# First full raw-semaphore version of the modulated linear layer plus expert-choice FFN kernel

A Trainium2 kernel in raw Bass, reviewed for correctness before it was run.

## The reference

~~~python
import numpy as np
import jax
import jax.numpy as jnp
def _softmax(x, axis=-1):
    return jax.nn.softmax(x, axis=axis)
def _gelu(x):
    return jax.nn.gelu(x, approximate=True)
def _silu(x):
    return jax.nn.silu(x)
def _sigmoid(x):
    return jax.nn.sigmoid(x)
def _layernorm(x, axis=-1, eps=1e-05):
    m = jnp.mean(x, axis=axis, keepdims=True)
    v = jnp.var(x, axis=axis, keepdims=True)
    return (x - m) / jnp.sqrt(v + eps)
def _scatter_add(tgt, idx, src, axis=0):
    return tgt.at[idx].add(src)
def _segment_sum(src, seg, n):
    return jax.ops.segment_sum(src, seg, n)
kernel_name = 'mk_adaln_ffn_d1_seqx_r2_54912a'
def setup_inputs(seed: int=0):
    np.random.seed(seed)
    _w = jnp.asarray
    def _rec_inputs():
        import jax
        import jax.numpy as jnp
        _rk = jax.random.key(seed)
        x = -7.109e-05 + 0.9999 * jax.random.normal(jax.random.fold_in(_rk, 1), (8, 512, 512), jnp.float32)
        _lenS = 512 - jax.random.randint(jax.random.fold_in(_rk, 7), (8,), 0, max(1, 512 // 4) + 1, jnp.int32)
        _lenS2 = 512 - jax.random.randint(jax.random.fold_in(_rk, 8), (8,), 0, max(1, 512 // 4) + 1, jnp.int32)
        cond_512 = 0.0061147 + 1.02565 * jax.random.normal(jax.random.fold_in(_rk, 11), (8, 256), jnp.float32)
        return (x, cond_512)
    x, cond_512 = _rec_inputs()
    def _L0_cond_setup():
        import jax, jax.numpy as jnp
        import numpy as np
        W_DIM = 256
        CLAMP = 256.0
        key = jax.random.key(seed)
        ks = jax.random.split(key, 6)
        B, L, C = (8, 4096, 512)
        return {'x': jax.random.normal(ks[0], (B, L, C), dtype=jnp.float32), 'w': jax.random.normal(ks[1], (B, W_DIM), dtype=jnp.float32), 'weight': jax.random.normal(ks[2], (C, C), dtype=jnp.float32), 'bias': jax.random.normal(ks[3], (C,), dtype=jnp.float32), 'affine_w': jax.random.normal(ks[4], (C, W_DIM), dtype=jnp.float32), 'affine_b': jnp.ones((C,), dtype=jnp.float32)}
    _L0_cond_all = _L0_cond_setup()
    _L0_cond_in = {k: v for k, v in _L0_cond_all.items() if k in ('weight', 'bias', 'affine_w', 'affine_b')}
    del _L0_cond_all
    def _L0_ffn_setup():
        import jax, jax.numpy as jnp
        import numpy as np
        from math import ceil
        CAPACITY_FACTOR = 2.0
        MIN_CAPACITY = 4
        key = jax.random.key(seed)
        ks = jax.random.split(key, 4)
        B, S, D, Di, E = (4, 1024, 512, 2048, 8)
        x = jax.random.normal(ks[0], (B, S, D), dtype=jnp.float32)
        Wr = jax.random.normal(ks[1], (D, E), dtype=jnp.float32) * D ** (-0.5)
        W1 = jax.random.normal(ks[2], (E, D, Di), dtype=jnp.float32) * D ** (-0.5)
        b1 = jnp.zeros((E, Di), dtype=jnp.float32)
        W2 = jax.random.normal(ks[3], (E, Di, D), dtype=jnp.float32) * Di ** (-0.5)
        b2 = jnp.zeros((E, D), dtype=jnp.float32)
        return {'x': x, 'Wr': Wr, 'W1': W1, 'b1': b1, 'W2': W2, 'b2': b2}
    _L0_ffn_all = _L0_ffn_setup()
    _L0_ffn_in = {k: v for k, v in _L0_ffn_all.items() if k in ('Wr', 'W1', 'b1', 'W2', 'b2')}
    del _L0_ffn_all
    return {'x': x, 'cond_512': cond_512, 'L0_cond_weight': _L0_cond_in['weight'], 'L0_cond_bias': _L0_cond_in['bias'], 'L0_cond_affine_w': _L0_cond_in['affine_w'], 'L0_cond_affine_b': _L0_cond_in['affine_b'], 'L0_ffn_Wr': _L0_ffn_in['Wr'], 'L0_ffn_W1': _L0_ffn_in['W1'], 'L0_ffn_b1': _L0_ffn_in['b1'], 'L0_ffn_W2': _L0_ffn_in['W2'], 'L0_ffn_b2': _L0_ffn_in['b2']}
def reference(x, cond_512, L0_cond_weight, L0_cond_bias, L0_cond_affine_w, L0_cond_affine_b, L0_ffn_Wr, L0_ffn_W1, L0_ffn_b1, L0_ffn_W2, L0_ffn_b2):
    import jax
    import jax.numpy as jnp
    def _L0_cond_ref(x, w, weight, bias, affine_w, affine_b):
        import jax, jax.numpy as jnp
        import numpy as np
        W_DIM = 256
        CLAMP = 256.0
        B, L, C = x.shape
        gain = 1.0 / np.sqrt(W_DIM).astype(np.float32)
        styles = w @ (affine_w * gain).T + affine_b
        ws = weight[None, :, :] * styles[:, None, :]
        dcoefs = jax.lax.rsqrt(jnp.sum(ws * ws, axis=2) + 1e-08)
        xm = x * styles[:, None, :]
        y = jnp.einsum('blc,oc->blo', xm, weight)
        y = y * dcoefs[:, None, :]
        y = jnp.clip(y + bias, -CLAMP, CLAMP)
        return y
    def _L0_ffn_ref(x, Wr, W1, b1, W2, b2):
        import jax, jax.numpy as jnp
        import numpy as np
        from math import ceil
        CAPACITY_FACTOR = 2.0
        MIN_CAPACITY = 4
        B, S, D = x.shape
        E = Wr.shape[1]
        N = B * S
        k = max(MIN_CAPACITY, ceil(N * CAPACITY_FACTOR / E))
        xt = x.reshape(N, D)
        scores = jax.nn.softmax(xt @ Wr, axis=-1)
        G, idx = jax.lax.top_k(scores.T, k)
        X_in = xt[idx]
        h = jax.nn.gelu(jnp.einsum('ekd,edh->ekh', X_in, W1) + b1[:, None, :], approximate=False)
        X_e = jnp.einsum('ekh,ehd->ekd', h, W2) + b2[:, None, :]
        contrib = (G[..., None] * X_e).reshape(E * k, D)
        out = jnp.zeros((N, D), dtype=x.dtype).at[idx.reshape(-1)].add(contrib)
        return out.reshape(B, S, D)
    x = x + _L0_ffn_ref(_L0_cond_ref(x, cond_512, L0_cond_weight, L0_cond_bias, L0_cond_affine_w, L0_cond_affine_b), L0_ffn_Wr, L0_ffn_W1, L0_ffn_b1, L0_ffn_W2, L0_ffn_b2)
    return x
_drawn_inputs = setup_inputs
def setup_inputs(seed=0):
    import zlib
    import numpy as np
    out = dict(_drawn_inputs(seed))
    spreads = {'L0_cond_affine_b': (1.0, 0.2), 'L0_ffn_b1': (0.0, 0.272), 'L0_ffn_b2': (0.0, 0.1)}
    factors = {}
    for name, (base, spread) in spreads.items():
        noise = np.random.default_rng([zlib.crc32(name.encode()), seed]).standard_normal(out[name].shape)
        drawn = base * np.exp(spread * noise) if base else spread * noise
        out[name] = jnp.asarray(drawn.astype(out[name].dtype))
    for name, factor in factors.items():
        out[name] = (out[name] * factor).astype(out[name].dtype)
    return out
~~~

## The kernel

A first version; none has passed the check yet.

The kernel computes the style-modulated projection, routes 4096 tokens to eight experts by exact top-1024 selection, and runs each expert's GELU FFN with a gated scatter-add onto x. Large matmuls use a three-pass float32r high/low split to approach fp32 accuracy. Selection is a 30-step bitwise threshold search followed by prefix ranks and one-hot matmuls that yield index and gate lists. One 64 KiB buffer `R` serves first as scratch and then as the expert weight store. Hand-written semaphores overlap the five engines.

~~~python
import concourse.bass as bass
from concourse import mybir
from contextlib import ExitStack
def adaln_moe_kernel(nc, xT, x, condT, WT, biasT, affWT, affbT, WrT, W1, b1T, W2, b2, out):
    f32 = mybir.dt.float32
    f32r = mybir.dt.float32r
    bf16 = mybir.dt.bfloat16
    i32 = mybir.dt.int32
    u32 = mybir.dt.uint32
    ALU = mybir.AluOpType
    ACT = mybir.ActivationFunctionType
    AX = mybir.AxisListType
    NB = 8
    NT = 32
    E = 8
    K = 1024
    NU = 2 * E
    NJ = 16
    NBLK = NU * NJ
    CLAMP = 256.0
    y_d = nc.dram_tensor("y_rows", (NT * 128, 512), f32, kind="Internal").ap()
    ctx = ExitStack()
    with ctx:
        def sb(name, shape, dt):
            return ctx.enter_context(nc.sbuf_tensor(name, shape, dt))
        def pb(name):
            return ctx.enter_context(nc.psum_tensor(name, [128, 512], f32))
        def sem(name):
            return ctx.enter_context(nc.semaphore(name))
        R = sb("Rraw", [128, NJ, 1024], f32)
        W1S = sb("W1S", [128, 3, 2, 512], f32r)
        W2S = sb("W2S", [128, 3, 2, 512], f32r)
        XT = sb("XT", [128, 2, 2, 4, 512], f32r)
        HS = sb("HS", [128, 3, 2, 512], f32r)
        HF = sb("HF", [128, 2, 512], f32)
        XR = sb("XR", [128, 4, 512], f32)
        OB = sb("OB", [128, 4, 512], f32)
        B2 = sb("B2", [128, 2, 512], f32)
        OH = sb("OH", [128, 2, 8, 128], bf16)
        RH = sb("RH", [128, 5, NT, 8], bf16)
        V = sb("V", [128, 5, NT, 8], bf16)
        HM = sb("HM", [128, NT, 8], bf16)
        S = sb("S", [128, NT, E], f32)
        S2 = sb("S2", [128, 256], f32)
        slo = sb("slo", [128, NT, E], i32)
        shi = sb("shi", [128, NT, E], i32)
        ident = sb("ident", [128, 128], f32)
        io128 = sb("io128", [128, 128], f32)
        BO = sb("BO", [128, 128], bf16)
        TRI = sb("TRI", [128, 128], bf16)
        b1 = sb("b1", [128, E * NJ], f32)
        idx = sb("idx", [128, E, 8], u32)
        G = sb("G", [128, E, 8], f32)
        IM = sb("IM", [128, 40], f32)
        idf = sb("idf", [128, 8], f32)
        gs = sb("gs", [128, 8], f32)
        cand = sb("cand", [128, 1], i32)
        mbit = sb("mbit", [128, 1], i32)
        cnt = sb("cnt", [128, 1], bf16)
        r1 = sb("r1", [128, 4], bf16)
        r2 = sb("r2", [128, 4], bf16)
        r3 = sb("r3", [128, 4], bf16)
        offs = sb("offs", [128, 4], f32)
        affb = sb("affb", [128, 4], f32)
        biasc = sb("biasc", [128, 4], f32)
        wr = sb("wr", [128, 4, E], f32)
        cT = sb("cT", [128, 2, NB], f32)
        sty = sb("sty", [128, 4, NB], f32)
        sty2 = sb("sty2", [128, 4, NB], f32)
        dv = sb("dv", [128, 4, NB], f32)
        dsq = sb("dsq", [128, 4, NB], f32)
        dr = sb("dr", [128, 4, NB], f32)
        de = sb("de", [128, 4, NB], f32)
        dco = sb("dco", [128, 4, NB], f32)
        mx = sb("mx", [128, 4], f32)
        lg = sb("lg", [128, 4, E], f32)
        ex = sb("ex", [128, 4, E], f32)
        sm = sb("sm", [128, 4], f32)
        rs = sb("rs", [128, 4], f32)
        def slot2(s):
            return R[:, s:s + 2, :].rearrange("p s n -> p (s n)").rearrange("p (c n) -> p c n", c=4)
        XB = [slot2(14), slot2(12)]
        YT = [slot2(10), slot2(8)]
        WTraw = slot2(6)
        WSQ = slot2(4)
        AWT = R[:, 2, :].rearrange("p (k n) -> p k n", k=2)
        sg = R[:, 3, 0:256]
        se = R[:, 3, 256:512]
        mg = R[:, 3, 512:768]
        me = R[:, 3, 768:1024]
        sa = R[:, 4, 0:256]
        sbq = R[:, 4, 256:512]
        junk = R[:, 4, 512:768]
        sr = R[:, 5, 0:256]
        sr2 = R[:, 5, 256:512]
        sli = sb("sli", [128, NT * E], i32)
        Jt = sb("Jt", [128, 128], i32)
        Jm = sb("Jm", [128, 128], i32)
        BB = [pb(f"BB{i}") for i in range(4)]
        AB = [pb(f"AB{i}") for i in range(2)]
        TB = pb("TB")
        IB = pb("IB")
        def wt(hl, c):
            return W1S[:, c, hl, :] if c < 3 else W2S[:, 0, hl, :]
        def asf(ap):
            return ap.bitcast(f32)
        s_c = {n: sem(f"s_c_{n}") for n in ("aff", "small", "wt", "bias", "b1")}
        s_x = [sem(f"s_x{i}") for i in range(2)]
        s_id = sem("s_id")
        s_cst = sem("s_cst")
        s_sp = sem("s_sp")
        s_sty = sem("s_sty")
        s_wsq = sem("s_wsq")
        s_dp = sem("s_dp")
        s_dvv = sem("s_dvv")
        s_dsq = sem("s_dsq")
        s_dco = sem("s_dco")
        s_wth = sem("s_wth")
        s_wtl = sem("s_wtl")
        s_xmh = sem("s_xmh")
        s_xml = sem("s_xml")
        s_cp = sem("s_cp")
        s_ce = sem("s_ce")
        s_cl = sem("s_cl")
        s_rt = sem("s_rt")
        s_lg = sem("s_lg")
        s_ex = sem("s_ex")
        s_S = sem("s_S")
        s_yt = sem("s_yt")
        s_yra = sem("s_yra")
        s_yrv = sem("s_yrv")
        s_yd = [sem(f"s_yd{i}") for i in range(4)]
        s_o0 = sem("s_o0")
        s_s2t = sem("s_s2t")
        s_s2 = sem("s_s2")
        s_cnt = sem("s_cnt")
        s_pc = sem("s_pc")
        s_rr = sem("s_rr")
        s_off = sem("s_off")
        s_slot = sem("s_slot")
        s_slt = sem("s_slt")
        s_sli = sem("s_sli")
        s_V = sem("s_V")
        s_free = sem("s_free")
        s_v = sem("s_v")
        s_p = sem("s_p")
        s_R = sem("s_R")
        s_oh = sem("s_oh")
        s_im = sem("s_im")
        s_imc = sem("s_imc")
        s_idx = sem("s_idx")
        s_raw = [sem(f"s_raw{j}") for j in range(NJ)]
        s_w1h = sem("s_w1h")
        s_w1l = sem("s_w1l")
        s_w2h = sem("s_w2h")
        s_w2l = sem("s_w2l")
        s_A = sem("s_A")
        s_B = sem("s_B")
        s_Bt = sem("s_Bt")
        s_g = sem("s_g")
        s_hl = sem("s_hl")
        s_ev = sem("s_ev")
        s_ob = sem("s_ob")
        s_sc = sem("s_sc")
        s_gat = [sem(f"s_gat{i}") for i in range(4)]
        s_T = sem("s_T")
        s_xh = sem("s_xh")
        s_xl = sem("s_xl")
        s_b2 = [sem(f"s_b2{i}") for i in range(2)]
        block = ctx.enter_context(nc.Block())
        @block.sync
        def _(eng):
            eng.dma_start(AWT, affWT).then_inc(s_c["aff"], 16)
            eng.dma_start(cT[:, :, :], condT).then_inc(s_c["aff"], 16)
            eng.dma_start(affb[:, :], affbT).then_inc(s_c["aff"], 16)
            eng.dma_start(WTraw, WT).then_inc(s_c["wt"], 16)
            eng.dma_start(XB[0], xT[0]).then_inc(s_x[0], 16)
            eng.dma_start(XB[1], xT[1]).then_inc(s_x[1], 16)
            eng.dma_start(biasc[:, :], biasT).then_inc(s_c["bias"], 16)
            eng.dma_start(wr[:, :, :], WrT).then_inc(s_c["small"], 16)
            eng.dma_start(b1[:, :], b1T).then_inc(s_c["b1"], 16)
            def load_w(e, j):
                eng.dma_start(R[:, j, 0:512], W1[e, j]).then_inc(s_raw[j], 16)
                eng.dma_start(R[:, j, 512:1024], W2[e, j]).then_inc(s_raw[j], 16)
            def load_b2(e):
                eng.dma_start(B2[:, e % 2, :], b2[e:e + 1, :].partition_broadcast(128)
                              if False else b2[e:e + 1, :].broadcast_to([128, 512])).then_inc(s_b2[e % 2], 16)
            load_w(0, 0)
            load_w(0, 1)
            load_b2(0)
            load_b2(1)
            def store_rows(b):
                for t in range(4 * b, 4 * b + 4):
                    if t % 2 == 0:
                        eng.wait_ge(s_yra, t // 2 + 1)
                    else:
                        eng.wait_ge(s_yrv, t // 2 + 1)
                    eng.dma_start(y_d[128 * t:128 * t + 128, :], OB[:, t % 4, :]).then_inc(s_yd[t % 4], 16)
            for b in range(2, NB):
                eng.wait_ge(s_xmh, 4 * (b - 1))
                eng.wait_ge(s_xml, 4 * (b - 1))
                eng.dma_start(XB[b % 2], xT[b]).then_inc(s_x[b % 2], 16)
                if b >= 3:
                    store_rows(b - 3)
            for b in range(NB - 3, NB):
                store_rows(b)
            eng.wait_ge(s_yt, NT)
            eng.wait_ge(s_rt, NB)
            eng.wait_ge(s_wth, 4)
            eng.wait_ge(s_wtl, 4)
            for j in list(range(6, NJ)) + [2]:
                load_w(0, j)
            eng.wait_ge(s_free, 1)
            for j in range(3, 6):
                load_w(0, j)
            for e in range(1, E):
                for j in range(NJ):
                    eng.wait_ge(s_w2h, 32 * (e - 1) + 16 + j + 1)
                    eng.wait_ge(s_w2l, 32 * (e - 1) + 16 + j + 1)
                    load_w(e, j)
                    if e >= 2 and j == 4:
                        eng.wait_ge(s_ev, 8 * (e - 1))
                        load_b2(e)
            for i in range(4):
                eng.wait_ge(s_yd[i], 16 * 8)
            eng.wait_ge(s_sc, 64 * NU)
        @block.gpsimd
        def _(eng):
            eng.memset(ident[:, :], 0.0).then_inc(s_p, 1)
            eng.wait_ge(s_p, 1)
            eng.affine_select(out=ident[:, :], in_=ident[:, :], compare_op=ALU.not_equal, fill=1.0,
                              base=0, pattern=[[-1, 128]], channel_multiplier=1).then_inc(s_id, 1)
            eng.iota(io128[:, :], pattern=[[1, 128]], base=0, channel_multiplier=0,
                     allow_small_or_imprecise_dtypes=True).then_inc(s_cst, 1)
            eng.iota(Jt[:, :], pattern=[[1, 128]], base=128, channel_multiplier=-1).then_inc(s_cst, 1)
            eng.iota(V[:, 0, :, :], pattern=[[0, 256]], base=0, channel_multiplier=1,
                     allow_small_or_imprecise_dtypes=True).then_inc(s_cst, 1)
            eng.iota(V[:, 1, :, :], pattern=[[1, NT], [0, 8]], base=0, channel_multiplier=0,
                     allow_small_or_imprecise_dtypes=True).then_inc(s_cst, 1)
            eng.wait_ge(s_xmh, 4 * (NB - 1))
            eng.dma_start(out.rearrange("(a b) d -> a (b d)", a=512), x.rearrange("(a b) d -> a (b d)", a=512)).then_inc(s_o0, 16)
            Sf = S[:, :, :].rearrange("p t e -> p (t e)")
            Vf = [V[:, i, :, :].rearrange("p t e -> p (t e)") for i in range(5)]
            eng.wait_ge(s_S, NB)
            eng.wait_ge(s_wsq, 1)
            eng.wait_ge(s_dp, 1)
            eng.tensor_copy(Vf[2], Sf).then_inc(s_p, 1)
            eng.wait_ge(s_p, 2)
            eng.tensor_tensor(sr, Sf, Vf[2], ALU.subtract).then_inc(s_p, 1)
            eng.wait_ge(s_p, 3)
            eng.tensor_copy(Vf[3], sr).then_inc(s_p, 1)
            eng.wait_ge(s_p, 4)
            eng.tensor_tensor(sr2, sr, Vf[3], ALU.subtract).then_inc(s_p, 1)
            eng.wait_ge(s_p, 5)
            eng.tensor_copy(Vf[4], sr2).then_inc(s_V, 1)
            def gather(u):
                eng.wait_ge(s_idx, u // 2 + 1)
                for t in range(4):
                    c = 4 * (u % 2) + t
                    if u:
                        eng.wait_ge(s_T, 4 * (u - 1) + t + 1)
                    eng.indirect_dma_start(
                        XR[:, t, :], None, y_d[:, :],
                        bass.IndirectOffsetOnAxis(idx[:, u // 2, c:c + 1], 0),
                        bounds_check=NT * 128 - 1, oob_is_err=True).then_inc(s_gat[t], 16)
            def scatter(u):
                if u == 0:
                    eng.wait_ge(s_o0, 16)
                else:
                    eng.wait_ge(s_sc, 64 * u)
                for t in range(4):
                    c = 4 * (u % 2) + t
                    eng.wait_ge(s_ob, 4 * u + t + 1)
                    eng.indirect_dma_start(
                        out[:, :], bass.IndirectOffsetOnAxis(idx[:, u // 2, c:c + 1], 0),
                        OB[:, t, :], None,
                        bounds_check=NT * 128 - 1, oob_is_err=True,
                        compute_op=ALU.add).then_inc(s_sc, 16)
            for i in range(4):
                eng.wait_ge(s_yd[i], 16 * 8)
            gather(0)
            gather(1)
            for u in range(NU):
                scatter(u)
                if u + 2 < NU:
                    gather(u + 2)
        @block.scalar
        def _(eng):
            eng.wait_ge(s_c["wt"], 16)
            eng.activation(WSQ, WTraw, ACT.Square).then_inc(s_wsq, 1)
            for c in range(4):
                eng.activation(wt(0, c), WTraw[:, c, :], ACT.Copy).then_inc(s_wth, 1)
            eng.wait_ge(s_sty, 1)
            def xm_hi(b):
                eng.wait_ge(s_x[b % 2], 16 * (b // 2 + 1))
                if b >= 2:
                    eng.wait_ge(s_cp, 4 * (b - 1))
                for c in range(4):
                    eng.activation(XT[:, b % 2, 0, c, :], XB[b % 2][:, c, :], ACT.Copy,
                                   scale=sty[:, c, b:b + 1]).then_inc(s_xmh, 1)
            def row_evac(t):
                eng.wait_ge(s_yt, t + 1)
                if t >= 4:
                    eng.wait_ge(s_yd[t % 4], 16 * (t // 4))
                eng.activation(OB[:, t % 4, :], TB[:, :], ACT.Copy).then_inc(s_yra, 1)
            xm_hi(0)
            xm_hi(1)
            eng.wait_ge(s_dvv, 1)
            eng.activation(dsq[:, :, :], dv[:, :, :], ACT.Sqrt).then_inc(s_dsq, 1)
            eng.wait_ge(s_dco, 1)
            eng.wait_ge(s_c["bias"], 16)
            for b in range(NB + 1):
                if b < NB:
                    for o in range(4):
                        eng.wait_ge(s_cp, 4 * b + o + 1)
                        if b >= 2:
                            eng.wait_ge(s_rt, b - 1)
                            eng.wait_ge(s_yt, 4 * (b - 1))
                        eng.activation(YT[b % 2][:, o, :], BB[o][:, :], ACT.Identity,
                                       scale=dco[:, o, b:b + 1], bias=biasc[:, o:o + 1]).then_inc(s_ce, 1)
                    if b + 2 < NB:
                        xm_hi(b + 2)
                if b >= 1:
                    eng.wait_ge(s_lg, b)
                    eng.activation(ex[:, :, :], lg[:, :, :], ACT.Exp).then_inc(s_ex, 1)
                    row_evac(4 * (b - 1))
                    row_evac(4 * (b - 1) + 2)
            def w1_hi(i):
                j = i % NJ
                eng.wait_ge(s_raw[j], 32 * (i // 32 + 1))
                if i >= 3:
                    eng.wait_ge(s_A, i - 2)
                elif i < 3:
                    eng.wait_ge(s_cp, 4 * NB)
                eng.activation(W1S[:, i % 3, 0, :], R[:, j, 0:512], ACT.Copy).then_inc(s_w1h, 1)
            def w2_hi(i):
                j = i % NJ
                eng.wait_ge(s_raw[j], 32 * (i // 32 + 1))
                if i >= 3:
                    eng.wait_ge(s_B, i - 2)
                eng.activation(W2S[:, i % 3, 0, :], R[:, j, 512:1024], ACT.Copy).then_inc(s_w2h, 1)
            def x_hi(u, t):
                n = 4 * u + t
                eng.wait_ge(s_T, n + 1)
                eng.activation(XT[:, u % 2, 0, :, 128 * t:128 * t + 128],
                               TB[:, :].rearrange("p (c n) -> p c n", c=4), ACT.Copy).then_inc(s_xh, 1)
            w1_hi(0)
            w1_hi(1)
            for t in range(4):
                x_hi(0, t)
            for i in range(NBLK):
                if i + 2 < NBLK:
                    w1_hi(i + 2)
                w2_hi(i)
                eng.wait_ge(s_A, i + 1)
                if i >= 2:
                    eng.wait_ge(s_hl, i - 1)
                bias = b1[:, (i // 32) * NJ + i % NJ:(i // 32) * NJ + i % NJ + 1]
                if i == 0:
                    eng.wait_ge(s_c["b1"], 16)
                eng.activation(HF[:, i % 2, :], AB[i % 2][:, :], ACT.Gelu, bias=bias)
                eng.activation(HS[:, i % 3, 0, :], AB[i % 2][:, :], ACT.Gelu, bias=bias).then_inc(s_g, 1)
                u, j = i // NJ, i % NJ
                if u + 1 < NU and j in (4, 6, 8, 10):
                    x_hi(u + 1, (j - 4) // 2)
        @block.vector
        def _(eng):
            chain = [0]
            def link(ins):
                chain[0] += 1
                ins.then_inc(s_v, 1)
                eng.wait_ge(s_v, chain[0])
            eng.wait_ge(s_c["wt"], 16)
            eng.wait_ge(s_c["aff"], 48)
            eng.wait_ge(s_sp, 1)
            link(eng.scalar_tensor_tensor(sty[:, :, :], IB[:, 0:32].rearrange("p (c b) -> p c b", c=4), 1.0 / 16.0,
                                          affb[:, :, None].broadcast_to([128, 4, NB]), ALU.mult, ALU.add))
            eng.tensor_tensor(sty2[:, :, :], sty[:, :, :], sty[:, :, :], ALU.mult).then_inc(s_sty, 1)
            for c in range(4):
                eng.wait_ge(s_wth, c + 1)
                eng.tensor_tensor(wt(1, c), WTraw[:, c, :], asf(wt(0, c)), ALU.subtract).then_inc(s_wtl, 1)
            def xm_lo(b):
                eng.wait_ge(s_x[b % 2], 16 * (b // 2 + 1))
                for c in range(4):
                    eng.wait_ge(s_xmh, 4 * b + c + 1)
                    eng.scalar_tensor_tensor(XT[:, b % 2, 1, c, :], XB[b % 2][:, c, :], sty[:, c, b:b + 1],
                                             asf(XT[:, b % 2, 0, c, :]), ALU.mult, ALU.subtract).then_inc(s_xml, 1)
            xm_lo(0)
            eng.wait_ge(s_dp, 1)
            eng.tensor_scalar(dv[:, :, :], TB[:, 0:32].rearrange("p (c b) -> p c b", c=4), 1e-8, None,
                              ALU.add).then_inc(s_dvv, 1)
            xm_lo(1)
            eng.wait_ge(s_dsq, 1)
            link(eng.reciprocal(dr[:, :, :], dsq[:, :, :]))
            link(eng.tensor_tensor(de[:, :, :], dv[:, :, :], dr[:, :, :], ALU.mult))
            link(eng.tensor_tensor(de[:, :, :], de[:, :, :], dr[:, :, :], ALU.mult))
            link(eng.tensor_scalar(de[:, :, :], de[:, :, :], -0.5, 1.5, ALU.mult, ALU.add))
            eng.tensor_tensor(dco[:, :, :], dr[:, :, :], de[:, :, :], ALU.mult).then_inc(s_dco, 1)
            eng.wait_ge(s_cst, 4)
            link(eng.tensor_scalar(Jm[:, :], Jt[:, :], 7, None, ALU.bitwise_and))
            link(eng.tensor_scalar(BO[:, :], Jm[:, :], 0.0, None, ALU.is_equal))
            link(eng.scalar_tensor_tensor(TRI[:, :], Jt[:, :], 128.0, BO[:, :], ALU.is_gt, ALU.mult))
            def row_evac(t):
                eng.wait_ge(s_yt, t + 1)
                if t >= 4:
                    eng.wait_ge(s_yd[t % 4], 16 * (t // 4))
                eng.tensor_copy(OB[:, t % 4, :], IB[:, :]).then_inc(s_yrv, 1)
            for b in range(NB + 1):
                if b < NB:
                    for o in range(4):
                        eng.wait_ge(s_ce, 4 * b + o + 1)
                        yv = YT[b % 2][:, o, :]
                        eng.tensor_scalar(yv, yv, -CLAMP, CLAMP, ALU.max, ALU.min).then_inc(s_cl, 1)
                    if b + 2 < NB:
                        xm_lo(b + 2)
                if b >= 1:
                    q = b - 1
                    eng.wait_ge(s_rt, q + 1)
                    L = AB[q % 2][:, 0:32].rearrange("p (t e) -> p t e", t=4)
                    link(eng.tensor_reduce(mx[:, :], L, AX.X, ALU.max))
                    if q:
                        eng.wait_ge(s_ex, q)
                    eng.tensor_tensor(lg[:, :, :], L, mx[:, :, None].broadcast_to([128, 4, E]),
                                      ALU.subtract).then_inc(s_lg, 1)
                    if b < NB:
                        row_evac(4 * q + 1)
                        row_evac(4 * q + 3)
                    eng.wait_ge(s_ex, q + 1)
                    link(eng.tensor_reduce(sm[:, :], ex[:, :, :], AX.X, ALU.add))
                    link(eng.reciprocal(rs[:, :], sm[:, :]))
                    eng.tensor_tensor(S[:, 4 * q:4 * q + 4, :], ex[:, :, :],
                                      rs[:, :, None].broadcast_to([128, 4, E]), ALU.mult).then_inc(s_S, 1)
                    if b == NB:
                        row_evac(4 * q + 1)
                        row_evac(4 * q + 3)
            eng.memset(cand[:, :], 1 << 29)
            eng.wait_ge(s_s2t, 1)
            link(eng.tensor_copy(S2[:, :], AB[0][:, 0:256]))
            for n, bit in enumerate(range(29, -1, -1)):
                eng.tensor_scalar(junk, S2[:, :], cand[:, :].bitcast(f32), None, ALU.is_ge, ALU.add,
                                  accum_out=cnt[:, :]).then_inc(s_cnt, 1)
                eng.wait_ge(s_pc, n + 1)
                link(eng.tensor_scalar(mbit[:, :], AB[1][:, 0:1], float(K), float(1 << bit), ALU.is_lt, ALU.mult))
                half = (1 << (bit - 1)) if bit else 0
                link(eng.scalar_tensor_tensor(cand[:, :], mbit[:, :], half, cand[:, :],
                                              ALU.bitwise_or, ALU.bitwise_xor))
            thr = cand[:, :].bitcast(f32)
            eng.tensor_scalar(mg, S2[:, :], thr, None, ALU.is_gt)
            link(eng.tensor_scalar(me, S2[:, :], thr, None, ALU.is_equal))
            for h in range(2):
                q = slice(128 * h, 128 * h + 128)
                eng.tensor_tensor_scan(sg[:, q], mg[:, q], mg[:, q], 0.0, ALU.add, ALU.max)
                last = eng.tensor_tensor_scan(se[:, q], me[:, q], me[:, q], 0.0, ALU.add, ALU.max)
            link(last)
            eng.memset(r2[:, :], 0.0)
            eng.memset(r3[:, :], 0.0)
            eng.tensor_copy(r1[:, 0:2], sg[:, 127:256:128])
            link(eng.tensor_copy(r1[:, 2:4], se[:, 127:256:128]))
            eng.tensor_copy(r2[:, 1:4:2], r1[:, 0:4:2])
            link(eng.tensor_tensor(r3[:, 2:3], r1[:, 0:1], r1[:, 1:2], ALU.add))
            eng.tensor_copy(r3[:, 3:4], r3[:, 2:3]).then_inc(s_rr, 1)
            eng.wait_ge(s_off, 1)
            link(eng.tensor_copy(offs[:, :], AB[1][:, 0:4]))
            for h in range(2):
                q = slice(128 * h, 128 * h + 128)
                eng.scalar_tensor_tensor(sa[:, q], sg[:, q], offs[:, h:h + 1], mg[:, q], ALU.add, ALU.mult)
                last = eng.scalar_tensor_tensor(sbq[:, q], se[:, q], offs[:, 2 + h:3 + h], me[:, q], ALU.add, ALU.mult)
            link(last)
            eng.tensor_tensor(sa, sa, sbq, ALU.add).then_inc(s_slot, 1)
            eng.wait_ge(s_slt, 1)
            link(eng.tensor_scalar(sli[:, :], AB[0][:, 0:256], -1.0, None, ALU.add))
            eng.tensor_scalar(slo[:, :, :].rearrange("p t e -> p (t e)"), sli[:, :], 127, None, ALU.bitwise_and)
            link(eng.tensor_scalar(shi[:, :, :].rearrange("p t e -> p (t e)"), sli[:, :], 7, None,
                                   ALU.arith_shift_right))
            eng.wait_ge(s_V, 1)
            eng.engine_nop().then_inc(s_free, 1) if False else None
            def build_rhs(e):
                if e:
                    eng.wait_ge(s_im, 4 * e)
                link(eng.tensor_tensor(HM[:, :, :], shi[:, :, e:e + 1].broadcast_to([128, NT, 8]),
                                       io128[:, None, 0:8].broadcast_to([128, NT, 8]), ALU.is_equal))
                eng.tensor_tensor(RH[:, :, :, :], V[:, :, :, e:e + 1].broadcast_to([128, 5, NT, 8]),
                                  HM[:, None, :, :].broadcast_to([128, 5, NT, 8]), ALU.mult).then_inc(s_R, 1)
            def build_oh(e, q):
                n = 4 * e + q
                if n >= 2:
                    eng.wait_ge(s_im, n - 1)
                eng.tensor_tensor(OH[:, n % 2, :, :],
                                  slo[:, 8 * q:8 * q + 8, e:e + 1].broadcast_to([128, 8, 128]),
                                  io128[:, None, :].broadcast_to([128, 8, 128]), ALU.is_equal).then_inc(s_oh, 1)
            def finish_idx(e):
                eng.wait_ge(s_im, 4 * e + 4)
                eng.tensor_copy(IM[:, :], IB[:, 0:40]).then_inc(s_imc, 1)
                eng.wait_ge(s_imc, e + 1)
                link(eng.scalar_tensor_tensor(idf[:, :], IM[:, 8:16], 128.0, IM[:, 0:8], ALU.mult, ALU.add))
                eng.tensor_tensor(gs[:, :], IM[:, 16:24], IM[:, 24:32], ALU.add)
                link(eng.tensor_copy(idx[:, e, :], idf[:, :]))
                eng.tensor_tensor(G[:, e, :], gs[:, :], IM[:, 32:40], ALU.add).then_inc(s_idx, 1)
            build_rhs(0)
            for q in range(4):
                build_oh(0, q)
            finish_idx(0)
            def w1_lo(i):
                eng.wait_ge(s_w1h, i + 1)
                eng.tensor_tensor(W1S[:, i % 3, 1, :], R[:, i % NJ, 0:512], asf(W1S[:, i % 3, 0, :]),
                                  ALU.subtract).then_inc(s_w1l, 1)
            def w2_lo(i):
                eng.wait_ge(s_w2h, i + 1)
                eng.tensor_tensor(W2S[:, i % 3, 1, :], R[:, i % NJ, 512:1024], asf(W2S[:, i % 3, 0, :]),
                                  ALU.subtract).then_inc(s_w2l, 1)
            def x_lo(u, t):
                n = 4 * u + t
                eng.wait_ge(s_T, n + 1)
                eng.wait_ge(s_xh, n + 1)
                q = slice(128 * t, 128 * t + 128)
                eng.tensor_tensor(XT[:, u % 2, 1, :, q], TB[:, :].rearrange("p (c n) -> p c n", c=4),
                                  asf(XT[:, u % 2, 0, :, q]), ALU.subtract).then_inc(s_xl, 1)
            def evac_add(u):
                e = u // 2
                eng.wait_ge(s_b2[e % 2], 16 * (e // 2 + 1))
                if u == 0:
                    for t in range(4):
                        eng.wait_ge(s_yd[t], 16 * 8)
                else:
                    eng.wait_ge(s_sc, 64 * u)
                for t in range(4):
                    eng.wait_ge(s_Bt, 4 * u + t + 1)
                    eng.tensor_tensor(OB[:, t, :], BB[t][:, :], B2[:, e % 2, :], ALU.add).then_inc(s_ev, 1)
            def evac_mul(u):
                e = u // 2
                for t in range(4):
                    c = 4 * (u % 2) + t
                    eng.wait_ge(s_ev, 4 * u + t + 1)
                    eng.tensor_scalar(OB[:, t, :], OB[:, t, :], G[:, e, c:c + 1], None, ALU.mult).then_inc(s_ob, 1)
            w1_lo(0)
            w1_lo(1)
            for t in range(4):
                x_lo(0, t)
            for i in range(NBLK + 2):
                if i + 2 < NBLK:
                    w1_lo(i + 2)
                if i < NBLK:
                    w2_lo(i)
                    eng.wait_ge(s_g, i + 1)
                    eng.tensor_tensor(HS[:, i % 3, 1, :], HF[:, i % 2, :], asf(HS[:, i % 3, 0, :]),
                                      ALU.subtract).then_inc(s_hl, 1)
                u, j = i // NJ, i % NJ
                if u >= 1 and j == 1:
                    evac_add(u - 1)
                if u >= 1 and j == 2 and i < NBLK:
                    evac_mul(u - 1)
                if i == NBLK + 1:
                    evac_mul(NU - 1)
                if u + 1 < NU and j in (4, 6, 8, 10):
                    x_lo(u + 1, (j - 4) // 2)
                if u % 2 == 0 and u + 2 < NU:
                    e = u // 2 + 1
                    if j == 3:
                        build_rhs(e)
                    if j in (5, 7, 9, 11):
                        build_oh(e, (j - 5) // 2)
                    if j == 13:
                        finish_idx(e)
        @block.tensor
        def _(eng):
            mm = nc.tensor.matmul
            eng.wait_ge(s_c["aff"], 48)
            for c in range(4):
                for k in range(2):
                    last = mm(IB[:, 8 * c:8 * c + 8], AWT[:, k, 128 * c:128 * c + 128], cT[:, k, :],
                              start=(k == 0), stop=(k == 1))
            last.then_inc(s_sp, 1)
            eng.wait_ge(s_sty, 1)
            eng.wait_ge(s_wsq, 1)
            for o in range(4):
                for c in range(4):
                    last = mm(TB[:, 8 * o:8 * o + 8], WSQ[:, c, 128 * o:128 * o + 128], sty2[:, c, :],
                              start=(c == 0), stop=(c == 3))
            last.then_inc(s_dp, 1)
            eng.wait_ge(s_wth, 4)
            eng.wait_ge(s_wtl, 4)
            def cond(b):
                eng.wait_ge(s_xmh, 4 * b + 4)
                eng.wait_ge(s_xml, 4 * b + 4)
                for o in range(4):
                    if b:
                        eng.wait_ge(s_ce, 4 * (b - 1) + o + 1)
                    for c in range(4):
                        for n, (a, d) in enumerate(((0, 0), (0, 1), (1, 0))):
                            last = mm(BB[o][:, :], wt(a, c)[:, 128 * o:128 * o + 128], XT[:, b % 2, d, c, :],
                                      start=(c == 0 and n == 0), stop=(c == 3 and n == 2))
                    last.then_inc(s_cp, 1)
            def router(b):
                eng.wait_ge(s_cl, 4 * b + 4)
                if b == 0:
                    eng.wait_ge(s_c["small"], 16)
                if b >= 2:
                    eng.wait_ge(s_lg, b - 1)
                for t in range(4):
                    for c in range(4):
                        last = mm(AB[b % 2][:, 8 * t:8 * t + 8], YT[b % 2][:, c, 128 * t:128 * t + 128],
                                  wr[:, c, :], start=(c == 0), stop=(c == 3))
                last.then_inc(s_rt, 1)
            def rows(b):
                for t in range(4 * b, 4 * b + 4):
                    bank = TB if t % 2 == 0 else IB
                    if t >= 2:
                        eng.wait_ge(s_yra if t % 2 == 0 else s_yrv, t // 2)
                    if t == 0:
                        eng.wait_ge(s_id, 1)
                        eng.wait_ge(s_dvv, 1)
                    q = slice(128 * (t - 4 * b), 128 * (t - 4 * b) + 128)
                    for c in range(4):
                        last = nc.tensor.transpose(bank[:, 128 * c:128 * c + 128], YT[b % 2][:, c, q], ident[:, :])
                    last.then_inc(s_yt, 1)
            cond(0)
            for b in range(1, NB + 1):
                if b < NB:
                    cond(b)
                router(b - 1)
                rows(b - 1)
            eng.wait_ge(s_S, NB)
            for h in range(2):
                last = nc.tensor.transpose(AB[0][:, 128 * h:128 * h + 128],
                                           S[:, 16 * h:16 * h + 16, :].rearrange("p t e -> p (t e)"), ident[:, :])
            last.then_inc(s_s2t, 1)
            for n in range(30):
                eng.wait_ge(s_cnt, n + 1)
                mm(AB[1][:, 0:1], BO[:, :], cnt[:, :], start=True, stop=True).then_inc(s_pc, 1)
            eng.wait_ge(s_rr, 1)
            mm(AB[1][:, 0:4], TRI[:, :], r1[:, :], start=True, stop=False)
            mm(AB[1][:, 0:4], BO[:, :], r2[:, :], start=False, stop=False)
            mm(AB[1][:, 0:4], BO[:, :], r3[:, :], start=False, stop=True).then_inc(s_off, 1)
            eng.wait_ge(s_slot, 1)
            for h in range(2):
                last = nc.tensor.transpose(AB[0][:, 128 * h:128 * h + 128], sa[:, 128 * h:128 * h + 128], ident[:, :])
            last.then_inc(s_slt, 1)
            def lists(e, q):
                if q == 0:
                    eng.wait_ge(s_R, e + 1)
                    if e:
                        eng.wait_ge(s_imc, e)
                    else:
                        eng.wait_ge(s_yrv, NT // 2)
                eng.wait_ge(s_oh, 4 * e + q + 1)
                for k in range(8):
                    t = 8 * q + k
                    last = mm(IB[:, 0:40].rearrange("p (v h) -> p v h", v=5), OH[:, (4 * e + q) % 2, k, :],
                              RH[:, :, t, :], start=(t == 0), stop=(t == NT - 1))
                last.then_inc(s_im, 1)
            def x_transpose(u, t):
                n = 4 * u + t
                eng.wait_ge(s_gat[t], 16 * (u + 1))
                if n:
                    eng.wait_ge(s_xl, n)
                else:
                    eng.wait_ge(s_yra, NT // 2)
                for c in range(4):
                    last = nc.tensor.transpose(TB[:, 128 * c:128 * c + 128], XR[:, t, 128 * c:128 * c + 128],
                                               ident[:, :])
                last.then_inc(s_T, 1)
            def A(i):
                u = i // NJ
                if i % NJ == 0:
                    eng.wait_ge(s_xh, 4 * u + 4)
                    eng.wait_ge(s_xl, 4 * u + 4)
                if i >= 2:
                    eng.wait_ge(s_g, i - 1)
                eng.wait_ge(s_w1h, i + 1)
                eng.wait_ge(s_w1l, i + 1)
                for c in range(4):
                    for n, (a, d) in enumerate(((0, 0), (0, 1), (1, 0))):
                        last = mm(AB[i % 2][:, :], W1S[:, i % 3, a, 128 * c:128 * c + 128], XT[:, u % 2, d, c, :],
                                  start=(c == 0 and n == 0), stop=(c == 3 and n == 2))
                last.then_inc(s_A, 1)
            def B(i):
                u, j = i // NJ, i % NJ
                eng.wait_ge(s_w2h, i + 1)
                eng.wait_ge(s_w2l, i + 1)
                eng.wait_ge(s_g, i + 1)
                eng.wait_ge(s_hl, i + 1)
                for t in range(4):
                    if j == 0 and u:
                        eng.wait_ge(s_ev, 4 * (u - 1) + t + 1)
                    for n, (a, d) in enumerate(((0, 0), (0, 1), (1, 0))):
                        last = mm(BB[t][:, :], HS[:, i % 3, a, 128 * t:128 * t + 128], W2S[:, i % 3, d, :],
                                  start=(j == 0 and n == 0), stop=(j == NJ - 1 and n == 2))
                    if j == NJ - 1:
                        last.then_inc(s_Bt, 1)
                if j == NJ - 1:
                    eng.wait_ge(s_Bt, 4 * u + 4)
                    eng.sem_inc(s_B, 1)
                else:
                    last.then_inc(s_B, 1)
            for q in range(4):
                lists(0, q)
            for t in range(4):
                x_transpose(0, t)
            for i in range(NBLK + 2):
                if i < NBLK:
                    A(i)
                u, j = i // NJ, i % NJ
                if u + 1 < NU and j in (4, 6, 8, 10):
                    x_transpose(u + 1, (j - 4) // 2)
                if u % 2 == 0 and u + 2 < NU and j in (5, 7, 9, 11):
                    lists(u // 2 + 1, (j - 5) // 2)
                if i >= 2:
                    B(i - 2)
_OUT = (8, 512, 512)
def kernel(x, cond_512, L0_cond_weight, L0_cond_bias, L0_cond_affine_w, L0_cond_affine_b, L0_ffn_Wr,
           L0_ffn_W1, L0_ffn_b1, L0_ffn_W2, L0_ffn_b2):
    import numpy as np
    import concourse.bacc as bacc
    from concourse import mybir
    from concourse.bass_utils import run_bass_kernel_spmd
    def chunks(a, n):
        a = np.asarray(a)
        return np.ascontiguousarray(a.reshape(n, 128, -1).transpose(1, 0, 2))
    x = np.asarray(x)
    arrays = {
        "xT": np.ascontiguousarray(x.reshape(8, 512, 4, 128).transpose(0, 3, 2, 1)),
        "x": np.ascontiguousarray(x.reshape(4096, 512)),
        "condT": chunks(np.asarray(cond_512).T, 2),
        "WT": chunks(np.asarray(L0_cond_weight).T, 4),
        "biasT": np.ascontiguousarray(np.asarray(L0_cond_bias).reshape(4, 128).T),
        "affWT": chunks(np.asarray(L0_cond_affine_w).T, 2),
        "affbT": np.ascontiguousarray(np.asarray(L0_cond_affine_b).reshape(4, 128).T),
        "WrT": chunks(L0_ffn_Wr, 4),
        "W1": np.ascontiguousarray(
            np.asarray(L0_ffn_W1).reshape(8, 4, 128, 16, 128).transpose(0, 3, 2, 1, 4)).reshape(8, 16, 128, 512),
        "b1T": np.ascontiguousarray(np.asarray(L0_ffn_b1).reshape(8, 16, 128).transpose(2, 0, 1)).reshape(128, 128),
        "W2": np.ascontiguousarray(np.asarray(L0_ffn_W2).reshape(8, 16, 128, 512)),
        "b2": np.ascontiguousarray(np.asarray(L0_ffn_b2)),
    }
    nc = bacc.Bacc("TRN2", target_bir_lowering=False, num_devices=1)
    f32 = mybir.dt.float32
    args = {n: nc.dram_tensor(f"in_{n}", a.shape, f32, kind="ExternalInput").ap() for n, a in arrays.items()}
    out = nc.dram_tensor("out_0", (4096, 512), f32, kind="ExternalOutput").ap()
    adaln_moe_kernel(nc, out=out, **args)
    r = run_bass_kernel_spmd(nc, [{f"in_{n}": a for n, a in arrays.items()}], core_ids=[0])
    return r.results[0]["out_0"].reshape(_OUT)
~~~

## The check

The check is the build for the chip, then a run in the instruction-level simulator with its race detector on. The run must end, and the outputs must be finite and agree with the reference within bounds. The ways it can end:

A. it passes
B. a data race: two accesses to the same memory (SBUF, PSUM or DRAM) that nothing orders, a PSUM bank conflict among them
C. a semaphore race: a wait that different increments can meet, or an increment or clear that is not ordered with a wait and can change what the wait sees
D. deadlock or hang: instructions wait on each other for ever, whether the build finds the cycle, the simulator stops, or the run times out
E. NaN or inf turns up in an output or on the way
F. wrong values: finite, but they differ from the reference by more than the check allows
G. a read of memory that was never written or still holds another tile's data, or an access out of bounds
H. the build refuses the kernel: no space, an operand or instruction that the hardware rules do not allow, or a check of the builder such as low-precision accumulation
I. the chip stops the program with an error

## The review, before the run

**Space.** `R` takes 64 KiB per partition and `XT` 32 KiB. `W1S`, `W2S` and `HS` take 12 KiB each, and the total is near 180 KiB. The Trainium skill's SBUF page gives about 208 KiB usable. PSUM has 4 `BB`, 2 `AB`, `TB` and `IB`, exactly eight banks. Semaphores stay under the 256 on the core, of which some are reserved.

**Projection phase.**
- `XB[b % 2]` is reloaded only after `s_xmh` and `s_xml` reach `4 * (b - 1)`, which is the end of trip b-2.
- `XT` is rewritten after `s_cp >= 4 * (b - 1)`.
- `YT` is rewritten after `s_rt >= b - 1` and `s_yt >= 4 * (b - 1)`.
- `BB[o]` is guarded by `s_ce`, and `AB` by `s_lg`.
- `TB` and `IB` rows are guarded by `s_yra` and `s_yrv`.
- `OB` slots wait on `s_yd[t % 4] >= 16 * (t // 4)`, with eight stores per slot.
- Row block r needs the stores of block r-1. SP issues these once `xm(r)` is done, two trips earlier on the compute engines, so there is no cycle here.

**Routing.**
- `s_cst` has four increments against a wait of 4, and `s_pc` and `s_cnt` alternate over 30 trips.
- Counts of at most 256 are exact in bf16.
- Slots are one-based. Unselected tokens become -1, so `shi` matches no column, and ties past 1024 give `shi >= 8`.
- Same-engine reads after writes go through `link` or a wait.

**Reuse of `R`.** Slots 6–15 and 2 are reloaded after `s_yt >= NT`, `s_rt`, `s_wth` and `s_wtl`. PE order makes these cover the last reads of `XB`, `YT`, `WTraw` and `AWT`. Slots 3–5 hold `sg`, `se`, `mg`, `me`, `sa`, `sbq`, `junk`, `sr` and `sr2`. They are reloaded only after SP's `eng.wait_ge(s_free, 1)`.

**Least trusted place: `s_free`.** It occurs three times: its creation, that SP wait, and this line in the Vector block:

`eng.engine_nop().then_inc(s_free, 1) if False else None`

Python takes the `else` arm, so neither the nop nor its increment is ever emitted. No other instruction increments `s_free`, so it stays at 0 and SP stops there.

The consequences are:
- `load_w(0, 3)` to `load_w(0, 5)` are never issued, so `s_raw[3]` stays at 0.
- ScalarE runs `w1_hi(0)`, `w1_hi(1)` and the four `x_hi(0, t)`.
- It then finishes trip i=0, including `w1_hi(2)`, because slot 2 is loaded before the `s_free` wait.
- Trip i=1 begins with `w1_hi(3)`, which waits for `s_raw[3] >= 32` for ever.
- VectorE halts in `w1_lo(3)` on `s_w1h >= 4`.
- PE cannot pass `A(2)`, which needs `s_g >= 2` from the blocked ScalarE.
- Pool waits in `scatter(0)` for `s_ob`.

All five engines are then blocked and nothing can release them.

**What could fail earlier.** Up to that point the producers and consumers above are ordered, and no two engines share a PSUM bank without a semaphore. The uncertain part is the builder. `accum_out=cnt[:, :]` sums into a bf16 tile, which a low-precision accumulation check may refuse. The `iota` with `pattern=[[0, 256]]` writes a [128, 32, 8] view. `eng.sem_inc(s_B, 1)` on PE and the integer immediates to bitwise ops also depend on the builder's acceptance. None of these is visibly illegal.

**FFN counts, apart from the hang.**
- `s_raw` uses `32 * (i // 32 + 1)` against two 16-count loads per expert.
- `s_sc` gains 64 per unit, and `s_ev` and `s_Bt` four per unit.
- The chain `evac_mul(u)`, `scatter(u)`, `gather(u+2)`, `x_transpose(u+2)` is acyclic.

**Numerics.** The high/low split and the three-part bf16 gate keep near-fp32 accuracy, so selection should be close to the reference.

Chances: A 1%, B 4%, C 2%, D 72%, E 1%, F 1%, G 2%, H 16%, I 1%.

Forecast: D

## The result

The version deadlocked.

~~~text
DeadlockException: Deadlock detected!
simulate(): machine quiescent with 17 timeline(s) still parked — deadlock:
  core 0 I-1473: parked on SemWait { wait: SyncWait { sync_type: semaphore, id: 156, ant_name: Some("s_raw3"), wait_mode: sem_ge_imm, wait_value: Some(32), wait_reg: None }, receive_overhead_ns: 4 }
  core 0 I-176: parked on SemWait { wait: SyncWait { sync_type: semaphore, id: 145, ant_name: Some("s_free"), wait_mode: sem_ge_imm, wait_value: Some(1), wait_reg: None }, receive_overhead_ns: 0 }
  core 0 I-4695: parked on SemWait { wait: SyncWait { sync_type: semaphore, id: 169, ant_name: Some("s_w1h"), wait_mode: sem_ge_imm, wait_value: Some(4), wait_reg: None }, receive_overhead_ns: 7 }
  core 0 I-4697: parked on DeviceAcquire { device: Engine { engine: DVE, component: WAIT_STAGE }, role: OTHER, parts: DeviceParts { mask: 65535, mode: 0 } }
  core 0 I-4699: parked on DeviceAcquire { device: Engine { engine: DVE, component: WAIT_STAGE }, role: OTHER, parts: DeviceParts { mask: 65535, mode: 0 } }
  core 0 I-4701: parked on DeviceAcquire { device: Engine { engine: DVE, component: WAIT_STAGE }, role: OTHER, parts: DeviceParts { mask: 65535, mode: 0 } }
  core 0 I-4703: parked on DeviceAcquire { device: Engine { engine: DVE, component: WAIT_STAGE }, role: OTHER, parts: DeviceParts { mask: 65535, mode: 0 } }
  core 0 I-4705: parked on DeviceAcquire { device: Engine { engine: DVE, component: WAIT_STAGE }, role: OTHER, parts: DeviceParts { mask: 65535, mode: 0 } }
  core 0 I-4707: parked on DeviceAcquire { device: Engine { engine: DVE, component: WAIT_STAGE }, role: OTHER, parts: DeviceParts { mask: 65535, mode: 0 } }
  core 0 I-4709: parked on DeviceAcquire { device: Engine { engine: DVE, component: WAIT_STAGE }, role: OTHER, parts: DeviceParts { mask: 65535, mode: 0 } }
  core 0 I-4711: parked on DeviceAcquire { device: Engine { engine: DVE, component: WAIT_STAGE }, role: OTHER, parts: DeviceParts { mask: 65535, mode: 0 } }
  core 0 I-4719: parked on DeviceAcquire { device: Engine { engine: DVE, component: ISSUE_QUEUE }, role: OTHER, parts: DeviceParts { mask: 65535, mode: 0 } }
  core 0 I-709: parked on SemWait { wait: SyncWait { sync_type: semaphore, id: 179, ant_name: Some("s_ob"), wait_mode: sem_ge_imm, wait_value: Some(1), wait_reg: None }, receive_overhead_ns: 8 }
  core 0 I-7795: parked on SemWait { wait: SyncWait { sync_type: semaphore, id: 176, ant_name: Some("s_g"), wait_mode: sem_ge_imm, wait_value: Some(2), wait_reg: None }, receive_overhead_ns: 12 }
  Core 0: SP is st
~~~

## The repair

A later version passed the same check. Against the failing version:

~~~diff
--- before.py
+++ after.py
@@ -141,7 +141,6 @@
         s_slt = sem("s_slt")
         s_sli = sem("s_sli")
         s_V = sem("s_V")
-        s_free = sem("s_free")
         s_v = sem("s_v")
         s_p = sem("s_p")
         s_R = sem("s_R")
@@ -183,8 +182,7 @@
                 eng.dma_start(R[:, j, 0:512], W1[e, j]).then_inc(s_raw[j], 16)
                 eng.dma_start(R[:, j, 512:1024], W2[e, j]).then_inc(s_raw[j], 16)
             def load_b2(e):
-                eng.dma_start(B2[:, e % 2, :], b2[e:e + 1, :].partition_broadcast(128)
-                              if False else b2[e:e + 1, :].broadcast_to([128, 512])).then_inc(s_b2[e % 2], 16)
+                eng.dma_start(B2[:, e % 2, :], b2[e:e + 1, :].broadcast_to([128, 512])).then_inc(s_b2[e % 2], 16)
             load_w(0, 0)
             load_w(0, 1)
             load_b2(0)
@@ -210,7 +208,8 @@
             eng.wait_ge(s_wtl, 4)
             for j in list(range(6, NJ)) + [2]:
                 load_w(0, j)
-            eng.wait_ge(s_free, 1)
+            eng.wait_ge(s_slt, 1)
+            eng.wait_ge(s_V, 1)
             for j in range(3, 6):
                 load_w(0, j)
             for e in range(1, E):
@@ -473,7 +472,6 @@
             link(eng.tensor_scalar(shi[:, :, :].rearrange("p t e -> p (t e)"), sli[:, :], 7, None,
                                    ALU.arith_shift_right))
             eng.wait_ge(s_V, 1)
-            eng.engine_nop().then_inc(s_free, 1) if False else None
             def build_rhs(e):
                 if e:
                     eng.wait_ge(s_im, 4 * e)
~~~

## Which parts matter

Each of these was run through the same check:

- only the part of the repair at lines 186 to 187 (from `eng.dma_start(B2[:, e % 2, :], b2[e:e + 1, :].partition_broadcast(128)`) of the failing version: deadlocked, as before
- only the part of the repair at lines 213 to 213 (from `eng.wait_ge(s_free, 1)`) of the failing version: passed the check
- only the part of the repair at lines 476 to 476 (from `eng.engine_nop().then_inc(s_free, 1) if False else None`) of the failing version: deadlocked, as before

## Why

**The fault.** Three lines of the failing version name `s_free`:
- its creation, `s_free = sem("s_free")`;
- SP's `eng.wait_ge(s_free, 1)`;
- the Vector line `eng.engine_nop().then_inc(s_free, 1) if False else None`.

In the last line the condition is the constant `False`. Python evaluates only the `None` arm while it builds the program, so no nop and no increment are emitted. Nothing else increments `s_free`, and it stays at 0.

**Code order.** In SP's stream, `load_w(0, 0)` and `load_w(0, 1)` come early, and slots 6–15 and 2 come later. Then comes the `s_free` wait, and only after it the loads of slots 3–5. In ScalarE's stream, the first wait on `s_raw[3]` is in `w1_hi(3)`, issued in FFN trip i=1. ScalarE therefore waits for a load that sits behind SP's wait, and SP waits for an increment that no engine holds. This is not a cycle: the chain ends in a missing producer.

**How the parked list comes about.**
- SP is parked on `s_free` for 1.
- `s_raw[3]` receives nothing. ScalarE finishes `w1_hi(0)` to `w1_hi(2)` and trip i=0, which leaves `s_w1h` at 3 and `s_g` at 1. In trip i=1 it parks on `s_raw3` for 32.
- VectorE finishes its trip i=0. Its trip i=1 begins with `w1_lo(3)`, which needs `s_w1h` at 4. The DVE entries on `WAIT_STAGE` and `ISSUE_QUEUE` fit later instructions held behind it.
- PE runs `A(0)` and `A(1)`. `A(2)` needs `s_g` at only i-1 = 1, so it passes, and `B(0)` has its inputs. `A(3)` needs `s_g` at 2 and parks.
- Pool has issued `gather(0)` and `gather(1)`, and parks in `scatter(0)` on `s_ob` for 1. That increment comes from `evac_mul(0)`, at i=18 in Vector's loop.

These are the five semaphores printed. The message counts 17 parked timelines and 14 are legible before it is cut.

**What removes it.** The run with only line 213 changed passed. That part replaces the `s_free` wait with `eng.wait_ge(s_slt, 1)` and `eng.wait_ge(s_V, 1)`, both of which have producers.

It is a cure, because the two waits cover the last routing uses of slots 3–5:
- PE increments `s_slt` on the final transpose of `sa`. That transpose waits for `s_slot`, which Vector raises on the last addition into `sa`, after its work on `sg`, `se`, `mg`, `me`, `sbq` and `junk`.
- Pool increments `s_V` on the copy that reads `sr2`, its last use of this scratch.
- The earlier contents, `WSQ`, are read by PE before the row transposes, and SP has already waited for those with `eng.wait_ge(s_yt, NT)`.

The pass was obtained with the race detector on.

**What has nothing to do with it.** Deleting the dead Vector line alone still deadlocked, as it must, since that line emitted nothing. Simplifying the `b2` load alone also deadlocked: its `if False else` already selected the `broadcast_to` arm. Deleting the semaphore's creation is cleanup, since the line-213 run passed without it.

**Not settled.** Whether making the dead line live would also have passed is not run. Whether either of the two new waits suffices alone is not run; by the code each covers a different reader, so both are needed.

## On a chip

Yes, a chip would hang too: SP would wait on `s_free` with no increment anywhere in the program, and the run would time out. This rests on the code and on the Trainium skill's "Debugging Trainium Hangs" page, which lists unsatisfiable semaphore waits among the causes of kernel hangs; no chip run is shown.

## The review in hindsight

The review was right in cause and letter. The deciding step was listing every occurrence of `s_free` and reading the third as Python evaluates it: "Python takes the `else` arm, so neither the nop nor its increment is ever emitted." It then followed the missing loads to `s_raw[3]`, `w1_hi(3)`, `w1_lo(3)` and `s_ob`, and the parked list confirms all of these.

There is one real slip. It says "PE cannot pass `A(2)`, which needs `s_g >= 2`". The code in `A` is `eng.wait_ge(s_g, i - 1)` for i >= 2, so `A(2)` needs 1, and ScalarE supplies that at the end of trip i=0. PE goes on through `A(2)` and `B(0)` and parks in `A(3)`. The threshold was right and the trip was one too early; putting i=2 into that line would have shown it. The conclusion does not change.

The 16% kept for a build refusal did not come about. The version reached the simulator, and the repaired version passed with `accum_out=cnt[:, :]`, the `iota` calls and `eng.sem_inc(s_B, 1)` unchanged.

## What to carry to other kernels

In hand-synchronised code, list for each semaphore every wait and every increment that is actually emitted, and evaluate Python conditions around the increments first: an arm under `if False` puts nothing in the program. When a wait guards reused memory, name the last instructions that read or write it on each engine, and check that the semaphores waited on are raised only once those have finished; semaphores they already raise may serve. Here `s_slt` and `s_V` did this without a separate flag. Deleting a dead producer cures nothing; the wait is what must change, or gain a live increment.
